# A change to a kernel

A Trainium2 kernel in Tile for eight cores. Each change is traced through the code before it is run; then its result is given, and at the end why.

## The inputs

From the reference program:

~~~python
kernel_name = 'mk_vit_tower_d1_tok_img1024_r4_cdf952'
~~~

The reference program's inputs, by name, type and shape, before any split over the cores:

~~~text
x: bfloat16 [16, 3, 256, 256]
L0_tok_scharr: bfloat16 [2, 1, 3, 3]
L0_attn_W_dq: bfloat16 [256, 64]
L0_attn_W_uq: bfloat16 [64, 256]
L0_attn_W_dkv: bfloat16 [256, 64]
L0_attn_W_uk: bfloat16 [64, 256]
L0_attn_W_uv: bfloat16 [64, 256]
L0_attn_W_o: bfloat16 [256, 256]
L0_ffn_weight: bfloat16 [256, 256]
~~~

## The kernel

This version passes the check below.

~~~python
import concourse.bass as bass
import concourse.tile as tile
from concourse import mybir
from concourse.libnrt import PhysicalAddress
from concourse.replica_groups import get_dma_mask_from_physical, logical_to_physical_core_id
F32 = mybir.dt.float32
F16 = mybir.dt.float16
BF16 = mybir.dt.bfloat16
ALU = mybir.AluOpType
ACT = mybir.ActivationFunctionType
AX = mybir.AxisListType.X
GRAY = (0.2989, 0.587, 0.114)
EPS = 1e-5
def input_shard_spec():
    return {"x": (("core_a", "core_b", "hbm"), None, None, None)}
def kernel(tc, ins, outs):
    nc = tc.nc
    x = ins["x"]
    out = outs[0]
    scharr = ins["L0_tok_scharr"]
    with (
        tc.sbuf_pool(name="const", bufs=1) as cp,
        tc.sbuf_pool(name="work", bufs=2) as wp,
        tc.sbuf_pool(name="pt", bufs=3) as ptp,
        tc.psum_pool(name="ps1", bufs=2) as ps1,
        tc.psum_pool(name="ps2", bufs=3) as ps2,
        tc.psum_pool(name="psm", bufs=1) as psm,
    ):
        with tc.manual_schedule():
            kb = cp.tile([128, 18], BF16, name="kb")
            nc.sync.dma_start(
                out=kb[:],
                in_=scharr[:, :, :, :].rearrange("e o y x -> (o e y x)").unsqueeze(0).broadcast_to([128, 18]),
            )
            X = cp.tile([128, 2, 2, 3, 256], BF16, name="X")
            Wd = cp.tile([128, 2, 2, 64], BF16, name="Wd")
            WU = cp.tile([128, 512], BF16, name="WU")
            Wo = cp.tile([128, 2, 256], BF16, name="Wo")
            Wf = cp.tile([128, 2, 256], BF16, name="Wf")
            def load_x(b):
                for r in range(2):
                    nc.sync.dma_start(
                        out=X[:, b, r],
                        in_=x[b, :, r * 128 : (r + 1) * 128, :].rearrange("c p w -> p c w"),
                    )
            load_x(0)
            nc.sync.dma_start(out=Wd[:, :, 0], in_=ins["L0_attn_W_dq"][:, :].rearrange("(t p) d -> p t d", p=128))
            nc.sync.dma_start(out=Wd[:, :, 1], in_=ins["L0_attn_W_dkv"][:, :].rearrange("(t p) d -> p t d", p=128))
            nc.sync.dma_start(out=WU[0:64, 0:256], in_=ins["L0_attn_W_uq"][:, :])
            nc.sync.dma_start(out=WU[64:128, 0:256], in_=ins["L0_attn_W_uk"][:, :])
            nc.sync.dma_start(out=WU[64:128, 256:512], in_=ins["L0_attn_W_uv"][:, :])
            load_x(1)
            nc.sync.dma_start(out=Wf[:], in_=ins["L0_ffn_weight"][:, :].rearrange("(t p) d -> p t d", p=128))
            nc.sync.dma_start(out=Wo[:], in_=ins["L0_attn_W_o"][:, :].rearrange("(t p) d -> p t d", p=128))
            warm = cp.tile([128, 1], F32, name="warm")
            nc.vector.memset(warm[:], 1.0)
            nc.scalar.activation(out=warm[:], in_=warm[:], func=ACT.Exp)
            zt = cp.tile([128, 512], BF16, name="zt")
            nc.gpsimd.memset(zt[:].bitcast(F32), 0.0)
            idf = cp.tile([128, 128], F32, name="idf")
            nc.gpsimd.memset(idf[:], 1.0)
            nc.gpsimd.affine_select(
                out=idf[:], in_=idf[:], pattern=[[1, 128]], compare_op=ALU.is_equal, fill=0.0,
                base=0, channel_multiplier=-1,
            )
            band = cp.tile([128, 3, 132], F16, name="band")
            nc.gpsimd.memset(band[:], 1.0)
            for dy in range(3):
                nc.gpsimd.affine_select(
                    out=band[:, dy], in_=band[:, dy], pattern=[[1, 132]], compare_op=ALU.is_equal,
                    fill=0.0, base=-3 + dy, channel_multiplier=-1,
                )
            G = cp.tile([128, 2, 2, 258], F16, name="G")
            nc.gpsimd.memset(G[:, :, :, 0:1], 0.0)
            nc.gpsimd.memset(G[:, :, :, 257:258], 0.0)
            T = cp.tile([128, 6, 386], F16, name="T")
            nc.vector.memset(T[:], 0.0)
            idb = cp.tile([128, 128], BF16, name="idb")
            idh = cp.tile([128, 128], F16, name="idh")
            nc.vector.tensor_copy(out=idb[:], in_=idf[:])
            nc.vector.tensor_copy(out=idh[:], in_=idf[:])
            pm = cp.tile([128, 2], F32, name="pm")
            cst = cp.tile([128, 2], F32, name="cst")
            for par in range(2):
                nc.vector.reduce_sum(
                    out=pm[:, par : par + 1], in_=idf[:].rearrange("p (j a c) -> p j a c", a=2, c=16)[:, :, par, :],
                    axis=mybir.AxisListType.XY,
                )
                nc.vector.reduce_sum(
                    out=cst[:, par : par + 1], in_=idf[:].rearrange("p (j c) -> p j c", c=32)[:, :, 16 - 16 * par], axis=AX
                )
            sel = cp.tile([128, 2, 128], F16, name="sel")
            ones = cp.tile([128, 256], F16, name="ones")
            crow = cp.tile([128, 2, 128], F16, name="crow")
            kbf = cp.tile([128, 2, 3, 3], F32, name="kbf")
            nc.vector.tensor_scalar(
                out=kbf[:].rearrange("p e y x -> p (e y x)"), in0=kb[:], scalar1=0.5, scalar2=None, op0=ALU.mult
            )
            P0 = cp.tile([128, 6, 132], F16, name="P0")
            P1 = cp.tile([128, 6, 132], F16, name="P1")
            P2 = cp.tile([128, 6, 132], F16, name="P2")
            def tap(dy, i, P, eng):
                k = kbf[:, i // 3, dy, i % 3 : i % 3 + 1]
                if eng is nc.scalar:
                    eng.activation(out=P[:, i], in_=band[:, dy], func=ACT.Copy, scale=k)
                else:
                    eng.tensor_scalar(out=P[:, i], in0=band[:, dy], scalar1=k, scalar2=None, op0=ALU.mult)
            def join_taps(e, last):
                i = slice(3 * e, 3 * e + 3)
                if last:
                    nc.vector.tensor_tensor(out=T[:, i, 128:260], in0=P0[:, i], in1=P1[:, i], op=ALU.add)
                else:
                    nc.vector.tensor_tensor(out=P1[:, i], in0=P1[:, i], in1=P2[:, i], op=ALU.add)
            t0 = [wp.tile([128, 2, 256], F32, name="t0") for b in range(2)]
            t1 = [wp.tile([128, 2, 256], F32, name="t1") for b in range(2)]
            def gray0(b, r):
                nc.scalar.mul(out=t0[b][:, r], in_=X[:, b, r, 0], mul=GRAY[0])
            def gray1(b, r):
                nc.vector.scalar_tensor_tensor(
                    out=t1[b][:, r], in0=X[:, b, r, 1], scalar=GRAY[1], in1=t0[b][:, r], op0=ALU.mult, op1=ALU.add
                )
            def gray2(b, r):
                nc.vector.scalar_tensor_tensor(
                    out=G[:, b, r, 1:257], in0=X[:, b, r, 2], scalar=GRAY[2], in1=t1[b][:, r], op0=ALU.mult,
                    op1=ALU.add,
                )
            def conv(b, gap=None):
                E = ps1.tile([128, 2, 512], F32, name="E", tag="s1")
                for e in range(2):
                    for r in range(2):
                        for dx in range(3):
                            nc.tensor.matmul(
                                E[:, r, e * 256 : e * 256 + 256], lhsT=T[:, e * 3 + dx, 130:258],
                                rhs=G[:, b, r, dx : dx + 256], start=(e == 0 and dx == 0), stop=False,
                                skip_group_check=True,
                            )
                if gap is not None:
                    gap()
                for e in range(2):
                    for dx in range(3):
                        last = e == 1 and dx == 2
                        nc.tensor.matmul(
                            E[:, 0, e * 256 : e * 256 + 256], lhsT=T[0:32, e * 3 + dx, 2:130],
                            rhs=G[0:32, b, 1, dx : dx + 256], start=False, stop=last, skip_group_check=True,
                        )
                        nc.tensor.matmul(
                            E[:, 1, e * 256 : e * 256 + 256], lhsT=T[96:128, e * 3 + dx, 258:386],
                            rhs=G[96:128, b, 0, dx : dx + 256], start=False, stop=last, skip_group_check=True,
                            tile_position=(96, 0),
                        )
                return E
            h = [cp.tile([128, 2, 256], F16, name=f"h{b}") for b in range(2)]
            hT = [None, None]
            QT, KT = [None] * 2, [None] * 2
            nhalf = cp.tile([128, 2], F32, name="nhalf")
            nc.vector.memset(nhalf[:], -0.5)
            def rstd(mv, tag):
                ve = wp.tile([128, 2], F32, name=f"ve{tag}")
                rs = wp.tile([128, 2], F32, name=f"rs{tag}")
                nc.vector.tensor_scalar(out=ve[:], in0=mv[:, :, 1], scalar1=EPS, scalar2=None, op0=ALU.add)
                nc.gpsimd.tensor_tensor(out=rs[:], in0=ve[:], in1=nhalf[:], op=ALU.pow)
                return rs
            def absolute(b, E, am, r):
                nc.scalar.activation(out=am[0][:, r], in_=E[:, r], func=ACT.Abs)
            def edge_tiles():
                return (
                    wp.tile([128, 2, 512], F16, name="a"), wp.tile([128, 2, 6], F32, name="st"),
                    wp.tile([128, 2, 2], F32, name="mv"),
                )
            def edge(b, am, r):
                nc.vector.tensor_tensor(out=h[b][:, r], in0=am[0][:, r, 0:256], in1=am[0][:, r, 256:512], op=ALU.add)
            def stat(src, am, r):
                nc.vector.bn_stats(out=am[1][:, r], in_=src[:, r])
            def aggr(am):
                for r in range(2):
                    nc.vector.bn_aggr(out=am[2][:, r], in_=am[1][:, r])
            def norm(b, am, rs):
                mv = am[2]
                hn = wp.tile([128, 2, 256], F16, name="hn")
                for r in range(2):
                    nc.vector.tensor_scalar(
                        out=hn[:, r], in0=h[b][:, r], scalar1=mv[:, r, 0:1], scalar2=rs[:, r : r + 1],
                        op0=ALU.subtract, op1=ALU.mult,
                    )
                return hn
            def transpose_h(b, hn):
                QT[b] = wp.tile([128, 2, 256], F16, name="QT")
                KT[b] = wp.tile([128, 2, 2, 256], F16, name="KT")
                hT[b] = wp.tile([128, 2, 2, 128], F16, name="hT")
                if b == 0:
                    tpt = []
                    for r in range(2):
                        tps = ps2.tile([128, 2, 128], F16, name="tps", tag="s2")
                        for t in range(2):
                            nc.tensor.transpose(tps[:, t], hn[:, r, t * 128 : (t + 1) * 128], idh[:])
                        tpt.append(tps)
                    nc.scalar.copy(out=hT[b][:, :, 0], in_=tpt[0][:])
                    nc.vector.tensor_copy(out=hT[b][:, :, 1], in_=tpt[1][:])
                else:
                    tps = ps2.tile([128, 2, 2, 128], F16, name="tps", tag="s2")
                    for r in range(2):
                        for t in range(2):
                            nc.tensor.transpose(tps[:, t, r], hn[:, r, t * 128 : (t + 1) * 128], idh[:])
                    nc.scalar.copy(out=hT[b][:], in_=tps[:])
            qkt = {}
            def project_q(b, gs, pool, tag):
                bank = pool.tile([128, 2, 256], F32, name=f"q{tag}", tag=tag)
                for g in gs:
                    qkt[b, g, 0] = bank
                    for t in range(2):
                        nc.tensor.matmul(
                            bank[:, g], lhsT=WQ[:, t, g * 128 : g * 128 + 128],
                            rhs=hT[b][:, t].rearrange("p r c -> p (r c)"), start=(t == 0), stop=(t == 1),
                        )
            def project_k(b, g, pool, tag, pars=(0, 1)):
                bank = pool.tile([128, 2, 256], F32, name=f"k{tag}", tag=tag)
                for i, par in enumerate(pars):
                    qkt[b, g, 1, par] = bank
                    o = bank[:, par]
                    nc.tensor.matmul(
                        o, lhsT=crow[:, par], rhs=ones[:], start=(i == 0), stop=False, skip_group_check=True
                    )
                    for t in range(2):
                        nc.tensor.matmul(
                            o, lhsT=WK[:, t, par, g * 128 : g * 128 + 128],
                            rhs=hT[b][:, t].rearrange("p r c -> p (r c)"), start=False, stop=(t == 1),
                            skip_group_check=True,
                        )
            def take_q(b, gs, eng=None):
                i = slice(gs[0], gs[-1] + 1)
                if eng is nc.vector:
                    eng.tensor_copy(out=QT[b][:, i], in_=qkt[b, gs[0], 0][:, i])
                else:
                    nc.scalar.copy(out=QT[b][:, i], in_=qkt[b, gs[0], 0][:, i])
            def take_k(b, g, pars=(0, 1), eng=None):
                i = slice(pars[0], pars[-1] + 1)
                if eng is nc.vector:
                    eng.tensor_copy(out=KT[b][:, g, i], in_=qkt[b, g, 1, pars[0]][:, i])
                else:
                    nc.scalar.copy(out=KT[b][:, g, i], in_=qkt[b, g, 1, pars[0]][:, i])
            def project_v(b):
                vps = ps2.tile([128, 2, 256], F32, name="vps", tag="s2")
                for r in range(2):
                    for t in range(2):
                        nc.tensor.matmul(
                            vps[:, r], lhsT=hT[b][:, t, r], rhs=WV[:, t], start=(t == 0), stop=(t == 1)
                        )
                qkt[b] = vps
            def take_v(b):
                nc.scalar.copy(out=VA[b][:, :, :, 0:16], in_=qkt[b][:].rearrange("p r (h d) -> p r h d", d=16))
            quad = lambda n: (n // 4, (n // 2) % 2, n % 2)
            s1t, s2t, mxt, r2t, ptt, ont = {}, {}, {}, {}, {}, {}
            Osb = [wp.tile([128, 2, 256], F16, name="Osb") for b in range(2)]
            def row_mm(o, lhsT, rhs, j, start, stop):
                nc.tensor.matmul(
                    o, lhsT=lhsT, rhs=rhs, start=start, stop=stop, skip_group_check=True, tile_position=(32 * j, 0)
                )
            diag = lambda ap: ap.rearrange("p (a c) -> p a c", c=128)[:, 0:3:2]
            def p1(n, half):
                b, g, par = quad(n)
                s1t[n, half] = ps1.tile([128, 2, 512], F32, name="s1", tag="s1")
                heads = [(2 * half + i, s1t[n, half][:, i, 0:384]) for i in range(2)]
                for j, o in heads:
                    rows = slice(32 * j, 32 * j + 32)
                    row_mm(diag(o), MQ[rows, 0], MK[rows], j, True, False)
                for j, o in heads:
                    rows = slice(32 * j, 32 * j + 32)
                    row_mm(o[:, 0:128], QT[b][rows, g, 0:128], KT[b][rows, g, par, 0:128], j, False, False)
                for j, o in heads:
                    rows = slice(32 * j, 32 * j + 32)
                    row_mm(o[:, 128:384], QT[b][rows, g, 128:256], KT[b][rows, g, par], j, False, True)
            def p2(n, half, wide=False):
                b, g, par = quad(n)
                if half == 0:
                    ptt[n] = ptp.tile([128, 4, 384], F16, name="PT")
                if wide:
                    s2w = ps1.tile([128, 2, 512], F32, name="s1", tag="s1")
                    heads = [(2 * half + i, s2w[:, i, 0:384]) for i in range(2)]
                else:
                    heads = [
                        (2 * half + i, ps2.tile([128, 512], F32, name="s2", tag="s2")[:, 0:384]) for i in range(2)
                    ]
                for j, o in heads:
                    rows = slice(32 * j, 32 * j + 32)
                    row_mm(diag(o), MK[rows, 0], MQ[rows], j, True, False)
                    row_mm(o[:, 0:256], KT[b][rows, g, par, 0:128], r2t[n][rows], j, False, False)
                    row_mm(o[:, 256:384], KT[b][rows, g, par, 128:256], r2t[n][rows, 128:256], j, False, True)
                s2t[n, half] = s2w[:, :, 0:384] if wide else heads
            def exps(n, half):
                if isinstance(s2t[n, half], list):
                    for j, o in s2t[n, half]:
                        nc.scalar.activation(out=ptt[n][:, j], in_=o, func=ACT.Exp, scale=64.0)
                else:
                    nc.scalar.activation(
                        out=ptt[n][:, 2 * half : 2 * half + 2], in_=s2t[n, half], func=ACT.Exp, scale=64.0
                    )
            def reduce(n, half):
                if half == 0:
                    mxt[n] = wp.tile([128, 4, 3], F32, name="mx")
                nc.vector.tensor_reduce(
                    out=mxt[n][:, 2 * half : 2 * half + 2],
                    in_=s1t[n, half][:, :, 0:384].rearrange("p s (a c) -> p s a c", c=128), axis=AX, op=ALU.max,
                    negate=True,
                )
            def negmax(n):
                c = 16 - 16 * (n % 2)
                nm = NM[n % 4]
                mx = mxt[n]
                nc.vector.tensor_copy(out=nm[:, 0, :, c], in_=mx[:, :, 0])
                nc.vector.tensor_tensor(out=nm[:, 1, :, c], in0=mx[:, :, 1], in1=mx[:, :, 2], op=ALU.min)
            def nt(n):
                b, g, par = quad(n)
                mnt = mb[:, 256:512]
                for i in range(2):
                    nc.tensor.matmul(
                        mb[:, 136:256], lhsT=zt[:, 0:128], rhs=zt[:, 0:120], start=True, stop=True,
                        skip_group_check=True,
                    )
                nc.tensor.matmul(
                    mnt, lhsT=sel[:, par], rhs=QT[b][:, g], start=True, stop=False, skip_group_check=True
                )
                for q in range(2):
                    nc.tensor.matmul(
                        mnt[:, q * 128 : q * 128 + 128], lhsT=NM[n % 4][:, q].rearrange("p a c -> p (a c)"),
                        rhs=idh[:], start=False, stop=True, skip_group_check=True,
                    )
                r2t[n] = wp.tile([128, 256], F16, name="R2")
                nc.scalar.copy(out=r2t[n][:], in_=mnt)
            def av(n):
                b, g, par = quad(n)
                PT = ptt[n]
                for j in range(4):
                    hg = g * 8 + 2 * j + par
                    nc.tensor.matmul(
                        mav[:, 0, j], lhsT=PT[:, j, 0:128], rhs=VA[b][:, 0, hg], start=True, stop=True,
                        skip_group_check=True,
                    )
                    nc.tensor.matmul(
                        mav[:, 1, j], lhsT=PT[:, j, 128:256], rhs=VA[b][:, 0, hg], start=True, stop=False,
                        skip_group_check=True,
                    )
                    nc.tensor.matmul(
                        mav[:, 1, j], lhsT=PT[:, j, 256:384], rhs=VA[b][:, 1, hg], start=False,
                        stop=True, skip_group_check=True,
                    )
            rct = {}
            def recip(n):
                rct[n] = wp.tile([128, 2, 4], F32, name="rc")
                nc.vector.reciprocal(out=rct[n][:], in_=mav[:, :, :, 16])
            def post(n):
                b, g, par = quad(n)
                if par == 0:
                    ont[n // 2] = wp.tile([128, 2, 4, 2, 16], F16, name="On")
                nc.vector.tensor_tensor(
                    out=ont[n // 2][:, :, :, par], in0=mav[:, :, :, 0:16],
                    in1=rct[n][:].unsqueeze(3).broadcast_to([128, 2, 4, 16]), op=ALU.mult,
                )
            def otrans(u):
                b, g = u // 2, u % 2
                ops = ps2.tile([128, 2, 128], F16, name="ops", tag="s2")
                for q in range(2):
                    nc.tensor.transpose(ops[:, q], ont[u][:, q].rearrange("p j a c -> p (j a c)"), idh[:])
                nc.scalar.copy(out=Osb[b][:, g], in_=ops[:].rearrange("p a c -> p (a c)"))
            Ys = [None, None]
            ppt = {}
            def wo(b, g):
                if g == 0:
                    ppt[b] = ps2.tile([128, 2, 256], F32, name="pp", tag="s2")
                for q in range(2):
                    nc.tensor.matmul(
                        ppt[b][:, q], lhsT=Osb[b][:, g, q * 128 : q * 128 + 128], rhs=Woh[:, g],
                        start=(g == 0 and q == 0), stop=(g == 1), skip_group_check=True,
                    )
            bk = [{}, {}]
            def back_tiles(b):
                v = bk[b]
                v["h2"] = wp.tile([128, 2, 256], F16, name="h2")
                v["st"] = wp.tile([128, 2, 6], F32, name="stb")
                v["mv"] = wp.tile([128, 2, 2], F32, name="mvb")
                v["ve"] = wp.tile([128, 2], F32, name="veb")
                v["rs"] = wp.tile([128, 2], F32, name="rsb")
                v["nT"] = wp.tile([128, 2, 2, 128], F16, name="nT")
                Ys[b] = wp.tile([128, 2, 256], BF16, name="Y")
            def back_h2(b, q):
                nc.vector.tensor_tensor(out=bk[b]["h2"][:, q], in0=ppt[b][:, q], in1=h[b][:, q], op=ALU.add)
            def back_t(b, q):
                tps = ps2.tile([128, 2, 128], F16, name="tps2", tag="s2")
                for t in range(2):
                    nc.tensor.transpose(tps[:, t], bk[b]["h2"][:, q, t * 128 : (t + 1) * 128], idh[:])
                nc.scalar.copy(out=bk[b]["nT"][:, :, q], in_=tps[:])
            def back_stats(b, q):
                v = bk[b]
                nc.vector.bn_stats(out=v["st"][:, q], in_=v["h2"][:, q])
                nc.vector.bn_aggr(out=v["mv"][:, q], in_=v["st"][:, q])
                nc.vector.tensor_scalar(
                    out=v["ve"][:, q : q + 1], in0=v["mv"][:, q, 1:2], scalar1=EPS, scalar2=None, op0=ALU.add
                )
                nc.gpsimd.tensor_tensor(
                    out=v["rs"][:, q : q + 1], in0=v["ve"][:, q : q + 1], in1=nhalf[:, 0:1], op=ALU.pow
                )
            def back_ffn(b, q):
                bk[b][q] = ps2.tile([128, 256], F32, name="fp", tag="s2")
                for t in range(2):
                    nc.tensor.matmul(
                        bk[b][q][:], lhsT=bk[b]["nT"][:, t, q], rhs=ST[:, t], start=(t == 0), stop=(t == 1)
                    )
            def back_y(b, q):
                v = bk[b]
                nc.vector.scalar_tensor_tensor(
                    out=Ys[b][:, q], in0=v[q][:], scalar=v["rs"][:, q : q + 1], in1=v["h2"][:, q], op0=ALU.mult,
                    op1=ALU.add,
                )
            wz = psm.tile([128, 512], F32, name="wz", tag="mb")
            def spin(n):
                for i in range(n):
                    nc.tensor.matmul(wz[:], lhsT=zt[:, 0:128], rhs=zt[:], start=True, stop=True)
            spin(12)
            for i in range(6):
                tap(1, i, P1, nc.vector)
            for i in range(4):
                tap(2, i, P2, nc.gpsimd)
            for i in range(2):
                tap(0, i, P0, nc.scalar)
            gray0(0, slice(0, 1))
            tap(0, 2, P0, nc.scalar)
            gray0(0, slice(1, 2))
            for i in range(4, 6):
                tap(2, i, P2, nc.scalar)
            for i in range(3, 6):
                tap(0, i, P0, nc.scalar)
            gray1(0, slice(0, 1))
            gray2(0, slice(0, 1))
            gray1(0, slice(1, 2))
            gray2(0, slice(1, 2))
            join_taps(0, False)
            join_taps(1, False)
            join_taps(0, True)
            join_taps(1, True)
            nc.vector.tensor_tensor(out=pm[:], in0=pm[:], in1=cst[:], op=ALU.add)
            for par in range(2):
                nc.vector.tensor_scalar(
                    out=sel[:, par], in0=idh[:], scalar1=pm[:, par : par + 1], scalar2=None, op0=ALU.mult
                )
            nc.gpsimd.memset(crow[:], 0.0)
            nc.gpsimd.memset(ones[:], 1.0)
            for par in range(2):
                nc.gpsimd.memset(
                    crow[0:1, par].rearrange("p (j c) -> p j c", c=32)[:, :, 16 - 16 * par : 17 - 16 * par], 1.0
                )
            WK = cp.tile([128, 2, 2, 256], F16, name="WK")
            nc.gpsimd.memset(WK[:].bitcast(F32), 0.0)
            mf = cp.tile([128, 2, 4, 32], BF16, name="mf")
            for side, (tail, fills) in enumerate(
                (
                    (0.0, (2.0**-49, 2.0**-16, 2.0**17, 2.0**50, 0.0)),
                    (-(2.0**70), (-(2.0**27), -(2.0**-6), -(2.0**-39), -(2.0**-72), 0.0)),
                )
            ):
                nc.gpsimd.memset(mf[:, side], tail)
                for n, fill in enumerate(fills):
                    nc.gpsimd.affine_select(
                        out=mf[:, side], in_=mf[:, side], pattern=[[0, 4], [-4, 32]], compare_op=ALU.is_ge, fill=fill,
                        base=-(4 - n), channel_multiplier=1,
                    )
            NM = [cp.tile([128, 2, 4, 32], F16, name=f"NM{i}") for i in range(4)]
            for i in range(4):
                nc.gpsimd.memset(NM[i][:].bitcast(F32), 0.0)
            VA = [cp.tile([128, 2, 16, 17], F16, name=f"VA{b}") for b in range(2)]
            for b in range(2):
                nc.gpsimd.memset(VA[b][:, :, :, 16:17], 1.0)
            tp = ps2.tile([128, 2, 128], BF16, name="tp", tag="s2")
            for t in range(2):
                nc.tensor.transpose(tp[:, t], Wd[:, t].rearrange("p a d -> p (a d)"), idb[:])
            WdT = cp.tile([128, 2, 128], BF16, name="WdT")
            nc.scalar.copy(out=WdT[:], in_=tp[:])
            WQ = cp.tile([128, 2, 256], F16, name="WQ")
            WV = cp.tile([128, 2, 256], F16, name="WV")
            E0 = conv(0)
            wq = ps2.tile([128, 2, 256], F32, name="wq", tag="s2")
            wk = [ps2.tile([128, 512], F32, name="wk", tag="s2") for t in range(2)]
            for t in range(2):
                nc.tensor.matmul(wk[t][:], lhsT=WdT[64:128, t], rhs=WU[64:128], start=True, stop=True)
            for t in range(2):
                nc.tensor.matmul(wq[:, t], lhsT=WdT[0:64, t], rhs=WU[0:64, 0:256], start=True, stop=True)
            gray0(1, slice(0, 1))
            gray0(1, slice(1, 2))
            sg0 = cp.tile([128, 2, 256], F16, name="sg0")
            sg = cp.tile([128, 2, 256], F16, name="sg")
            sgs = cp.tile([128, 2], F32, name="sgs")
            for r in range(2):
                gray1(1, slice(r, r + 1))
                gray2(1, slice(r, r + 1))
            nc.vector.tensor_scalar(out=sg0[:], in0=Wf[:], scalar1=0.0, scalar2=None, op0=ALU.is_lt)
            mps = ps2.tile([128, 2, 128], BF16, name="mps", tag="s2")
            def transpose_mask():
                for side in range(2):
                    nc.tensor.transpose(mps[:, side], mf[:, side].rearrange("p a c -> p (a c)"), idb[:])
            E1 = conv(1, transpose_mask)
            MQ = cp.tile([128, 2, 128], BF16, name="MQ")
            MK = cp.tile([128, 2, 128], BF16, name="MK")
            ST = cp.tile([128, 2, 256], F16, name="ST")
            def sign(ob):
                nc.vector.scalar_tensor_tensor(
                    out=sg[:, ob], in0=Wf[:, ob], scalar=0.0, in1=sg0[:, ob], op0=ALU.is_gt, op1=ALU.subtract,
                    accum_out=sgs[:, ob : ob + 1],
                )
            def center_sign():
                nc.vector.tensor_scalar(out=sgs[:], in0=sgs[:], scalar1=1.0 / 256.0, scalar2=None, op0=ALU.mult)
                for ob in range(2):
                    nc.vector.tensor_scalar(
                        out=sg[:, ob], in0=sg[:, ob], scalar1=sgs[:, ob : ob + 1], scalar2=None, op0=ALU.subtract
                    )
            def transpose_sign():
                sps = ps2.tile([128, 2, 2, 128], F16, name="sps", tag="s2")
                for ib in range(2):
                    for ob in range(2):
                        nc.tensor.transpose(sps[:, ib, ob], sg[:, ob, ib * 128 : (ib + 1) * 128], idh[:])
                nc.scalar.copy(out=ST[:], in_=sps[:].rearrange("p a b c -> p a (b c)"))
            am0, am1 = edge_tiles(), edge_tiles()
            for r in range(2):
                absolute(0, E0, am0, r)
            sign(0)
            heads = lambda ap: ap.rearrange("p (n a c) -> p n a c", a=2, c=16)
            for par in range(2):
                for t in range(2):
                    nc.scalar.copy(
                        out=heads(WK[:, t, par])[:, :, par], in_=heads(wk[t][:, 0:256])[:, :, par]
                    )
            for t in range(2):
                nc.scalar.copy(out=WV[:, t], in_=wk[t][:, 256:512])
            nc.scalar.mul(out=WQ[:], in_=wq[:], mul=0.25 / 64)
            edge(0, am0, 0)
            stat(h[0], am0, 0)
            edge(0, am0, 1)
            stat(h[0], am0, 1)
            aggr(am0)
            rs0 = rstd(am0[2], "a")
            nc.vector.tensor_copy(out=MQ[:], in_=mps[:, 0:1].broadcast_to([128, 2, 128]))
            nc.vector.tensor_copy(out=MK[:], in_=mps[:, 1:2].broadcast_to([128, 2, 128]))
            sign(1)
            hn0 = norm(0, am0, rs0)
            absolute(1, E1, am1, 0)
            spin(2)
            edge(1, am1, 0)
            transpose_h(0, hn0)
            absolute(1, E1, am1, 1)
            project_k(0, 0, ps2, "s2", (0,))
            project_q(0, (0,), ps2, "s2")
            project_k(0, 0, psm, "mb", (1,))
            stat(h[1], am1, 0)
            take_k(0, 0, (0,))
            take_q(0, (0,), nc.vector)
            edge(1, am1, 1)
            take_k(0, 0, (1,))
            stat(h[1], am1, 1)
            aggr(am1)
            Woh = cp.tile([128, 2, 256], F16, name="Woh")
            nc.gpsimd.tensor_copy(out=Woh[:], in_=Wo[:])
            every = [cp.tile([128, 8, 512], BF16, name=f"every{b}") for b in range(2)]
            def send(b):
                with tc.collective(
                    replica_groups=[list(range(8))], shared_outs=[every[b][:]], sems=1, alternate_barrier_sems=True
                ) as cc:
                    (sem,) = cc.sems
                    for arm in tc.SwitchCoreId([mybir.EngineType.Pool], n=128):
                        rank = arm.logical % 8
                        base = arm.logical - rank
                        dst = PhysicalAddress.from_phys(logical_to_physical_core_id(base), node_id=arm.pa.node_id)
                        if rank != 0:
                            mask = get_dma_mask_from_physical(int(arm) % 128, logical_to_physical_core_id(base))
                            cc.remote_dma(
                                every[b][:, rank], Ys[b][:].rearrange("p r w -> p (r w)"), remote_sem=sem,
                                pid=dst.pnc, routing_id=dst.rid, dma_engine_mask=mask,
                            )
                        else:
                            inc = 0
                            for o in range(1, 8):
                                m = get_dma_mask_from_physical(logical_to_physical_core_id(base + o), int(arm) % 128)
                                inc += bin(m).count("1")
                            cc.wait_entry_barrier(synchronizes=[every[b][:]])
                            cc.wait_inc(sem, inc, acquire=[every[b][:]])
            ov = out[:, :, :].rearrange("(c b) (r p) w -> b r p c w", b=2, p=128)
            def store(b):
                ev = every[b][:].rearrange("p c (r w) -> r p c w", r=2)
                yv = Ys[b][:].rearrange("p r w -> r p w")
                for r in range(2):
                    nc.sync.dma_start(out=ov[b, r, :, 0], in_=yv[r])
                for r in range(2):
                    nc.sync.dma_start(out=ov[b, r, :, 1:8], in_=ev[r, :, 1:8])
            p1(0, 0)
            p1(0, 1)
            for n in range(9):
                if n == 1:
                    mb = psm.tile([128, 512], F32, name="mb")
                    mav = mb[:, 0:136].rearrange("p (q j d) -> p q j d", q=2, j=4)
                if n >= 1:
                    nt(n - 1)
                if n == 1:
                    transpose_h(1, hn1)
                    project_k(1, 0, ps2, "s2")
                    project_q(1, (0, 1), ps2, "s2")
                    take_k(1, 0)
                    take_q(1, (0, 1))
                if n <= 7:
                    reduce(n, 0)
                if n >= 3:
                    recip(n - 3)
                    post(n - 3)
                if n <= 7:
                    reduce(n, 1)
                    negmax(n)
                if n + 1 <= 7:
                    p1(n + 1, 0)
                if n >= 2:
                    exps(n - 2, 1)
                if n >= 1:
                    p2(n - 1, 0, n == 8)
                    exps(n - 1, 0)
                if n >= 2:
                    av(n - 2)
                if n + 1 <= 7:
                    p1(n + 1, 1)
                if n >= 1:
                    p2(n - 1, 1, n == 8)
                if n == 0:
                    project_k(0, 1, ps2, "s2")
                    project_q(0, (1,), ps2, "s2")
                    project_v(0)
                    take_k(0, 1)
                    take_q(0, (1,))
                    take_v(0)
                    rs1 = rstd(am1[2], "a")
                    hn1 = norm(1, am1, rs1)
                    for b in range(2):
                        nc.gpsimd.memset(every[b][:].bitcast(F32), 0.0)
                if n == 2:
                    project_v(1)
                    take_v(1)
                    center_sign()
                if n == 3:
                    project_k(1, 1, ps2, "s2")
                    take_k(1, 1)
                if n == 4:
                    transpose_sign()
                    otrans(0)
                if n == 6:
                    otrans(1)
                if n == 7:
                    back_tiles(0)
                    wo(0, 0)
                    wo(0, 1)
                    back_h2(0, 0)
                    back_h2(0, 1)
                if n == 8:
                    back_t(0, 0)
                    back_t(0, 1)
                    back_stats(0, 0)
                    back_stats(0, 1)
                    back_ffn(0, 0)
                    back_ffn(0, 1)
                    back_y(0, 0)
                    back_y(0, 1)
                    send(0)
                    otrans(2)
            exps(7, 1)
            recip(6)
            post(6)
            av(7)
            recip(7)
            post(7)
            wo(1, 0)
            otrans(3)
            store(0)
            wo(1, 1)
            back_tiles(1)
            for q in range(2):
                back_h2(1, q)
                back_t(1, q)
                back_stats(1, q)
            for q in range(2):
                back_ffn(1, q)
                back_y(1, q)
            send(1)
            store(1)
~~~

## The check

Each version is built for the chip and then run in the instruction-level simulator with its race detector on. The run must end, and the outputs must be finite and agree with the reference within bounds. A version can fail by a data race, a semaphore race, a deadlock, NaN or inf, wrong values, a read of memory that it has not written, or a refusal by the build. The simulator fills memory that was never written with NaN and refuses most reads of bytes that still belong to an earlier tile. Tile gives a tile its slot at its first write; tiles of one tag take their slots in the order in which the code first writes them, while other ready work may be reordered; a deadlock over slots is found when the kernel is built.

## Change 1, to the kernel above

~~~diff
--- before.py
+++ after.py
@@ -311,7 +311,7 @@
             def nt(n):
                 b, g, par = quad(n)
                 mnt = mb[:, 256:512]
-                for i in range(2):
+                for i in range(4):
                     nc.tensor.matmul(
                         mb[:, 136:256], lhsT=zt[:, 0:128], rhs=zt[:, 0:120], start=True, stop=True,
                         skip_group_check=True,
@@ -595,33 +595,12 @@
                     mav = mb[:, 0:136].rearrange("p (q j d) -> p q j d", q=2, j=4)
                 if n >= 1:
                     nt(n - 1)
-                if n == 1:
-                    transpose_h(1, hn1)
-                    project_k(1, 0, ps2, "s2")
-                    project_q(1, (0, 1), ps2, "s2")
-                    take_k(1, 0)
-                    take_q(1, (0, 1))
                 if n <= 7:
                     reduce(n, 0)
-                if n >= 3:
-                    recip(n - 3)
-                    post(n - 3)
-                if n <= 7:
-                    reduce(n, 1)
-                    negmax(n)
                 if n + 1 <= 7:
                     p1(n + 1, 0)
                 if n >= 2:
-                    exps(n - 2, 1)
-                if n >= 1:
-                    p2(n - 1, 0, n == 8)
-                    exps(n - 1, 0)
-                if n >= 2:
                     av(n - 2)
-                if n + 1 <= 7:
-                    p1(n + 1, 1)
-                if n >= 1:
-                    p2(n - 1, 1, n == 8)
                 if n == 0:
                     project_k(0, 1, ps2, "s2")
                     project_q(0, (1,), ps2, "s2")
@@ -630,21 +609,46 @@
                     take_q(0, (1,))
                     take_v(0)
                     rs1 = rstd(am1[2], "a")
-                    hn1 = norm(1, am1, rs1)
                     for b in range(2):
                         nc.gpsimd.memset(every[b][:].bitcast(F32), 0.0)
+                if n >= 1:
+                    p2(n - 1, 0, n == 8)
+                    exps(n - 1, 0)
+                if n == 1:
+                    hn1 = norm(1, am1, rs1)
+                    transpose_h(1, hn1)
                 if n == 2:
+                    project_k(1, 0, ps2, "s2")
+                    take_k(1, 0)
+                if n == 3:
+                    project_q(1, (0, 1), ps2, "s2")
+                    take_q(1, (0, 1))
+                if n == 4:
                     project_v(1)
                     take_v(1)
-                    center_sign()
-                if n == 3:
+                if n == 5:
                     project_k(1, 1, ps2, "s2")
                     take_k(1, 1)
-                if n == 4:
+                if n == 6:
+                    otrans(0)
+                if n == 7:
+                    otrans(1)
+                if n <= 7:
+                    reduce(n, 1)
+                if n >= 2:
+                    recip(n - 2)
+                if n <= 7:
+                    negmax(n)
+                if n >= 2:
+                    post(n - 2)
+                if n + 1 <= 7:
+                    p1(n + 1, 1)
+                if n >= 1:
+                    p2(n - 1, 1, n == 8)
+                    exps(n - 1, 1)
+                if n == 3:
+                    center_sign()
                     transpose_sign()
-                    otrans(0)
-                if n == 6:
-                    otrans(1)
                 if n == 7:
                     back_tiles(0)
                     wo(0, 0)
@@ -662,9 +666,6 @@
                     back_y(0, 1)
                     send(0)
                     otrans(2)
-            exps(7, 1)
-            recip(6)
-            post(6)
             av(7)
             recip(7)
             post(7)
~~~

### Trace

1. The diff, hunk by hunk.
 - `nt`: `range(2)` becomes `range(4)`. There are two more matmuls per call into `mb[:, 136:256]` (pool `psm`, one bank), with operands from `zt`.
 - Loop head: the `n == 1` block is removed (`transpose_h(1, hn1)`, `project_k(1, 0, …)`, `project_q(1, (0, 1), …)` and their takes). `recip/post(n - 3)`, the early `reduce(n, 1)`, `negmax(n)`, `exps(n - 2, 1)`, `p2` and the second `p1` leave their places. `av(n - 2)` now follows `p1(n + 1, 0)`.
 - `n == 0` block: `hn1 = norm(...)` is removed here and placed at `n == 1`.
 - Image 1 projections are spread out: `project_k(1, 0)` at n=2, `project_q(1, (0, 1))` at n=3, `project_v(1)` at n=4, `project_k(1, 1)` at n=5. `otrans(0)` is at n=6 and `otrans(1)` at n=7. These use tag `s2` and tiles `QT`, `KT`, `VA`, `Osb`.
 - Later in the body: `reduce(n, 1)`, `recip(n - 2)`, `negmax(n)`, `post(n - 2)`, `p1(n + 1, 1)`, `p2(n - 1, 1)`, `exps(n - 1, 1)`. `center_sign` and `transpose_sign` come at n=3.
 - Tail: `exps(7, 1)`, `recip(6)`, `post(6)` are removed.

2. The extra dummy matmuls. Does `start=True` on `mb[:, 136:256]` spoil a group in the same bank? By the Trainium skill's PSUM page, a first matmul clears the bits of the whole bank on the written quadrants, but not the data. At n=3, `nt(2)` runs after `av(0)` and `post(0)` of n=2. Every `av` group is opened and finished inside `av`, so none is left open. Inside `nt`, the dummies precede `mnt`, whose own first matmul has `start=True`. Columns 136 to 255 have no reader. The operands `zt[:, 0:128]` and `zt[:, 0:120]` are covered by the memset of `zt`. The hunk is harmless.

3. Tag `s1`, two slots. Trip 0: `reduce(0, 0)`, then `p1(1, 0)` takes the slot of s1(0,0); `reduce(0, 1)`, then `p1(1, 1)` takes that of s1(0,1). Every trip has `reduce(n, h)` before `p1(n + 1, h)`. At n=8, `p2(7, 0, True)` and `p2(7, 1, True)` take the slots of s1(7,0) and s1(7,1), both reduced in trip 7. No cycle here.

4. Tag `s2`, three slots. Trip 0 writes k(0,1), q(0,1) and vps, and the three takes follow at once. Trip 1 writes two tiles in `p2(0, 0)`, read by `exps(0, 0)`, one `tps` read by the ACT copy, then two in `p2(0, 1)`, read by `exps(0, 1)`. Every group of at most three has its readers before the next group needs a slot. In n=8 each `p2` is wide and needs no `s2`. In these trips the consumer always stands ahead of the fourth write, so no slot cycle appears there.

5. `PT`, three slots, and the removed `exps(7, 1)`. `exps(n - 1, 1)` at n=8 is now `exps(7, 1)`, so the tail call is covered. `av(0)` at n=2 reads all four heads of PT(0): `exps(0, 0)` and `exps(0, 1)` both stand in n=1. `recip(6)` and `post(6)` are at n=8, and `av(7)` in the tail comes after them. Complete.

6. `On`, two slots. ont[0] is written by `post(0)` (n=2) and `post(1)` (n=3); ont[1] at n=4 and 5; ont[2] first by `post(4)` at n=6. `otrans(0)` stands in n=6 ahead of `post(4)`, so its slot is freed in time. `otrans(1)` at n=7 precedes `post(6)` at n=8, and also `wo(0, 1)` at n=7. `otrans(2)` at n=8 follows `post(5)` of n=7. Order holds.

7. `hn1`. `rs1` is written at n=0. `norm(1, am1, rs1)` and `transpose_h(1, hn1)` run in order at n=1, and that call also binds `QT[1]`, `KT[1]`, `hT[1]`. So from n=1 the names exist in Python, though only `hT[1]` has data.

8. Who writes `QT[1]` before its first reader? `quad = lambda n: (n // 4, (n // 2) % 2, n % 2)` gives quad(4) = (1, 0, 0). `p1(4, 0)` is called as `p1(n + 1, 0)` with n=3. It issues `row_mm(o[:, 0:128], QT[b][rows, g, 0:128], KT[b][rows, g, par, 0:128], …)` with b=1, g=0, rows 0 to 31 and 32 to 63.
 The order inside trip 3 is: `nt(2)`, `reduce(3, 0)`, `p1(4, 0)`, `av(1)`, `p2(2, 0)`, `exps(2, 0)`, then `if n == 3: project_q(1, (0, 1), ps2, "s2")` and `take_q(1, (0, 1))`. `take_q` is the only writer of `QT[1]`: `nc.scalar.copy(out=QT[b][:, i], …)`. It stands after the read in the same trip.

9. Could another writer or a reordering rescue it? `transpose_h` only calls `wp.tile` for `QT`, with no write. The old code had `take_q(1, (0, 1))` at n=1, two trips ahead; that call is removed. The body is under `tc.manual_schedule()`, and dependencies follow code order: the later copy becomes a write after the read and cannot feed it. The PE queue also has `p1(4, 0)` ahead of `project_q(1)`, and the Trainium skill states that matmuls start and complete in program order. So `p1(4, 0)` reads a tile with no write on every schedule. A tile gets its slot at its first write, so this tile has no bytes of its own yet.

10. `KT[1]`, group 0. `project_k(1, 0)` and `take_k(1, 0)` stand in n=2, before `p1(4, 0)` of n=3. That half is right.

11. `KT[1]`, group 1. quad(6) = (1, 1, 0). `p1(6, 0)` is called at n=5 near the top of the trip, while `project_k(1, 1)` and `take_k(1, 1)` stand lower in n=5. `KT[1][rows, 1, 0]` is read before its first write. This is the same fault again, two trips later.

12. `VA[1]`: `take_v(1)` at n=4 precedes `av(4)` at n=6. `sg`: `center_sign` and `transpose_sign` at n=3 follow `sign(0)` and `sign(1)`, and `ST` is first read at n=8. `NM`: `negmax(n)` in trip n precedes `nt(n)` in trip n+1. Nothing new here.

13. Weighing. Slots, banks and the dummy matmuls hold. The first fault met is at trip 3: `p1(4, 0)` takes `QT[1]` as its stationary operand before `take_q(1, (0, 1))`. It is certain on every schedule, and a second read of the same kind (`KT[1]` group 1) follows at trip 5. NaN in the scores would be the consequence if the read were let through, but the read of unwritten memory comes first. The forecast is a failure by reading a tile that was never written.

Verdict before the run: it reads memory that it has not written, or goes out of bounds (chance of passing: 3 in 100).

### Result

The version read memory that it had not written, or went out of bounds.

~~~text
concourse.bass_interp.WorkerFailure: Worker process crashed during simulation: 1 (exit code 1), 2 (exit code 1), 3 (exit code 1), 4 (exit code 1), 5 (exit code 1), 6 (exit code 1), 7 (exit code 1), 8 (exit code 1)
Worker 1 raised RuntimeError: Attempt to read data for sbuf tensor QT_510 (id: 77) accessed memory that's uninitialized
(The other workers' errors are in this exception's `raised`, and on stderr.)
~~~

## Trying a fix

Step 8 found it: the message's `QT_510` is `QT[1]`, which `p1(4, 0)` reads in trip 3 before `take_q(1, (0, 1))`. Step 11 names the same slip for `KT[1]` group 1 in trip 5. Both takes must stand one trip earlier.

~~~diff
--- before.py
+++ after.py
@@ -621,5 +621,4 @@
                     project_k(1, 0, ps2, "s2")
                     take_k(1, 0)
-                if n == 3:
                     project_q(1, (0, 1), ps2, "s2")
                     take_q(1, (0, 1))
@@ -627,5 +626,4 @@
                     project_v(1)
                     take_v(1)
-                if n == 5:
                     project_k(1, 1, ps2, "s2")
                     take_k(1, 1)
~~~

`QT[1]` is now filled in trip 2, ahead of `p1(4, 0)` in trip 3, and group 1 of `KT[1]` in trip 4, ahead of `p1(6, 0)` in trip 5. Trips 2 and 4 each write six `s2` tiles over three slots, but every tile's reader stands before the third write after it. `VA[1]`, `On`, `PT` and `s1` keep their order. A fault hidden behind the first read remains the main risk, and a small one. Chance of passing: 91 in 100.

The patched version passed the check.

The pass bears out steps 8 and 11 together; neither hunk was tested alone, and nothing was run on a chip. The patch cures the fault by putting both writes ahead of their reads. It gives up part of the spread: trips 2 and 4 each hold two projections, and trips 3 and 5 none. "Both takes must stand one trip earlier" is too strong: the code also allows a place in the same trip, above the `p1` that reads.

## Why change 1 failed

The rule comes from the stated check: never-written memory is NaN or refused. A copy that stands below a read in code order is ordered behind it by Tile and cannot feed it. Before the change `take_q(1, (0, 1))` stood in trip 1 and `take_k(1, 1)` in trip 3, each two trips ahead of its first reader.

A chip would be harmed too (not run): the scores of `p1(4, 0)` would be formed from whatever bytes lay there.

The trace in hindsight. The forecast was right, and by the true cause: steps 8 and 9 decided it.

The result agrees with step 9 that no reordering rescued the read. The second fault, step 11, was not reached in the failing run; the patched version does not have it. Step 9 rested in part on how Tile treats a read with no writer.

To carry over. When a software-pipelined loop is respread over trips, compute for each moved producer the trip of its first consumer, counting look-ahead calls such as `p1(n + 1, 0)`, and compare positions within the trip.
